# Reordering the tail of the pipelined step on three engines (PE masks and row transposes, ACT SiLU and decay rows, DVE off-diagonal scaling) with an added activation-table warm-up

A Trainium2 kernel in raw Bass, reviewed for correctness before it was run.

## The reference

~~~python
import numpy as np
import jax
import jax.numpy as jnp
def _softmax(x, axis=-1):
    return jax.nn.softmax(x, axis=axis)
def _gelu(x):
    return jax.nn.gelu(x, approximate=True)
def _silu(x):
    return jax.nn.silu(x)
def _sigmoid(x):
    return jax.nn.sigmoid(x)
def _layernorm(x, axis=-1, eps=1e-05):
    m = jnp.mean(x, axis=axis, keepdims=True)
    v = jnp.var(x, axis=axis, keepdims=True)
    return (x - m) / jnp.sqrt(v + eps)
def _scatter_add(tgt, idx, src, axis=0):
    return tgt.at[idx].add(src)
def _segment_sum(src, seg, n):
    return jax.ops.segment_sum(src, seg, n)
kernel_name = 'mk_recurrent_d1_jaxref_r8_b4e00b'
def setup_inputs(seed: int=0):
    np.random.seed(seed)
    _w = jnp.asarray
    def _L0_attn_setup():
        import jax, jax.numpy as jnp
        import numpy as np
        D_MODEL = 128
        STATE = 64
        HEADS = 8
        EXPAND = 2
        INNER = EXPAND * D_MODEL
        HEAD_DIM = INNER // HEADS
        PROJ_OUT = 2 * INNER + 2 * STATE + HEADS
        BATCH, SEQ = (2, 128)
        EPS = 1e-05
        def _layer_norm(x, gamma, beta):
            mu = jnp.mean(x, axis=-1, keepdims=True)
            xc = x - mu
            var = jnp.mean(xc * xc, axis=-1, keepdims=True)
            return xc * jax.lax.rsqrt(var + EPS) * gamma + beta
        def _mamba2(u, W_in, b_in, A_log, D_skip, dt_bias, W_out, b_out):
            B, L, _ = u.shape
            zxbcdt = u @ W_in + b_in
            z = zxbcdt[..., :INNER]
            xs = zxbcdt[..., INNER:2 * INNER].reshape(B, L, HEADS, HEAD_DIM)
            Bm = zxbcdt[..., 2 * INNER:2 * INNER + STATE]
            Cm = zxbcdt[..., 2 * INNER + STATE:2 * INNER + 2 * STATE]
            dt = jax.nn.softplus(zxbcdt[..., 2 * INNER + 2 * STATE:] + dt_bias)
            A = -jnp.exp(A_log)
            decay = jnp.exp(dt * A)
            dtx = dt[..., None] * xs
            def step(h, inp):
                dec_t, dtx_t, B_t, C_t = inp
                h = dec_t[:, :, None, None] * h + dtx_t[..., None] * B_t[:, None, None, :]
                y = jnp.einsum('bhpn,bn->bhp', h, C_t)
                return (h, y)
            h0 = jnp.zeros((B, HEADS, HEAD_DIM, STATE), u.dtype)
            scan_in = (jnp.moveaxis(decay, 1, 0), jnp.moveaxis(dtx, 1, 0), jnp.moveaxis(Bm, 1, 0), jnp.moveaxis(Cm, 1, 0))
            _, ys = jax.lax.scan(step, h0, scan_in)
            y = jnp.moveaxis(ys, 0, 1)
            y = y + D_skip[None, None, :, None] * xs
            y = y.reshape(B, L, INNER) * jax.nn.silu(z)
            return y @ W_out + b_out
        key = jax.random.key(seed)
        ks = jax.random.split(key, 6)
        g = lambda k, shape, sc: jax.random.normal(k, shape, jnp.float32) * sc
        return {'input_tensor': jax.random.normal(ks[0], (BATCH, SEQ, D_MODEL), jnp.float32), 'ln_gamma': jnp.ones((D_MODEL,), jnp.float32), 'ln_beta': jnp.zeros((D_MODEL,), jnp.float32), 'W_in': g(ks[1], (D_MODEL, PROJ_OUT), 0.02), 'b_in': jnp.zeros((PROJ_OUT,), jnp.float32), 'A_log': jnp.log(jnp.arange(1, HEADS + 1, dtype=jnp.float32)), 'D_skip': jnp.ones((HEADS,), jnp.float32), 'dt_bias': g(ks[2], (HEADS,), 0.1), 'W_out': g(ks[3], (INNER, D_MODEL), 0.02), 'b_out': jnp.zeros((D_MODEL,), jnp.float32)}
    _L0_attn_in = _L0_attn_setup()
    def _L0_ffn_setup():
        import jax, jax.numpy as jnp
        import numpy as np
        DIM = 128
        def _reference_tuple_inner(x, W_r, W_k, W_v, mu_r, mu_k):
            B, T, C = x.shape
            x_prev = jnp.concatenate([jnp.zeros((B, 1, C), x.dtype), x[:, :-1, :]], axis=1)
            xr = mu_r * x + (1.0 - mu_r) * x_prev
            xk = mu_k * x + (1.0 - mu_k) * x_prev
            r = jax.nn.sigmoid(jnp.einsum('btc,dc->btd', xr, W_r))
            k = jnp.einsum('btc,dc->btd', xk, W_k)
            k_act = jnp.square(jax.nn.relu(k))
            out = r * jnp.einsum('btc,dc->btd', k_act, W_v)
            new_state = x[:, -1, :]
            return (out, new_state)
        key = jax.random.key(seed)
        ks = jax.random.split(key, 6)
        B, T, C = (8, 256, DIM)
        x = jax.random.normal(ks[0], (B, T, C), dtype=jnp.float32)
        s = 1.0 / np.sqrt(C)
        W_r = jax.random.uniform(ks[1], (C, C), jnp.float32, -s, s)
        W_k = jax.random.uniform(ks[2], (C, C), jnp.float32, -s, s)
        W_v = jax.random.uniform(ks[3], (C, C), jnp.float32, -s, s)
        mu_r = jax.random.uniform(ks[4], (C,), jnp.float32)
        mu_k = jax.random.uniform(ks[5], (C,), jnp.float32)
        return {'x': x, 'W_r': W_r, 'W_k': W_k, 'W_v': W_v, 'mu_r': mu_r, 'mu_k': mu_k}
    _L0_ffn_in = _L0_ffn_setup()
    _d = {'L0_attn_input_tensor': _L0_attn_in['input_tensor'], 'L0_attn_ln_gamma': _L0_attn_in['ln_gamma'], 'L0_attn_ln_beta': _L0_attn_in['ln_beta'], 'L0_attn_W_in': _L0_attn_in['W_in'], 'L0_attn_b_in': _L0_attn_in['b_in'], 'L0_attn_A_log': _L0_attn_in['A_log'], 'L0_attn_D_skip': _L0_attn_in['D_skip'], 'L0_attn_dt_bias': _L0_attn_in['dt_bias'], 'L0_attn_W_out': _L0_attn_in['W_out'], 'L0_attn_b_out': _L0_attn_in['b_out'], 'L0_ffn_W_r': _L0_ffn_in['W_r'], 'L0_ffn_W_k': _L0_ffn_in['W_k'], 'L0_ffn_W_v': _L0_ffn_in['W_v'], 'L0_ffn_mu_r': _L0_ffn_in['mu_r'], 'L0_ffn_mu_k': _L0_ffn_in['mu_k']}
    _x0 = _d['L0_attn_input_tensor']
    _d['L0_attn_input_tensor'] = jax.random.normal(jax.random.fold_in(jax.random.key(seed), 1), (32, 256, 128), dtype=_x0.dtype)
    del _x0
    return _d
def reference(L0_attn_input_tensor, L0_attn_ln_gamma, L0_attn_ln_beta, L0_attn_W_in, L0_attn_b_in, L0_attn_A_log, L0_attn_D_skip, L0_attn_dt_bias, L0_attn_W_out, L0_attn_b_out, L0_ffn_W_r, L0_ffn_W_k, L0_ffn_W_v, L0_ffn_mu_r, L0_ffn_mu_k):
    def _L0_attn_ref(input_tensor, ln_gamma, ln_beta, W_in, b_in, A_log, D_skip, dt_bias, W_out, b_out):
        import jax, jax.numpy as jnp
        import numpy as np
        D_MODEL = 128
        STATE = 64
        HEADS = 8
        EXPAND = 2
        INNER = EXPAND * D_MODEL
        HEAD_DIM = INNER // HEADS
        PROJ_OUT = 2 * INNER + 2 * STATE + HEADS
        BATCH, SEQ = (2, 128)
        EPS = 1e-05
        def _layer_norm(x, gamma, beta):
            mu = jnp.mean(x, axis=-1, keepdims=True)
            xc = x - mu
            var = jnp.mean(xc * xc, axis=-1, keepdims=True)
            return xc * jax.lax.rsqrt(var + EPS) * gamma + beta
        def _mamba2(u, W_in, b_in, A_log, D_skip, dt_bias, W_out, b_out):
            B, L, _ = u.shape
            zxbcdt = u @ W_in + b_in
            z = zxbcdt[..., :INNER]
            xs = zxbcdt[..., INNER:2 * INNER].reshape(B, L, HEADS, HEAD_DIM)
            Bm = zxbcdt[..., 2 * INNER:2 * INNER + STATE]
            Cm = zxbcdt[..., 2 * INNER + STATE:2 * INNER + 2 * STATE]
            dt = jax.nn.softplus(zxbcdt[..., 2 * INNER + 2 * STATE:] + dt_bias)
            A = -jnp.exp(A_log)
            decay = jnp.exp(dt * A)
            dtx = dt[..., None] * xs
            def step(h, inp):
                dec_t, dtx_t, B_t, C_t = inp
                h = dec_t[:, :, None, None] * h + dtx_t[..., None] * B_t[:, None, None, :]
                y = jnp.einsum('bhpn,bn->bhp', h, C_t)
                return (h, y)
            h0 = jnp.zeros((B, HEADS, HEAD_DIM, STATE), u.dtype)
            scan_in = (jnp.moveaxis(decay, 1, 0), jnp.moveaxis(dtx, 1, 0), jnp.moveaxis(Bm, 1, 0), jnp.moveaxis(Cm, 1, 0))
            _, ys = jax.lax.scan(step, h0, scan_in)
            y = jnp.moveaxis(ys, 0, 1)
            y = y + D_skip[None, None, :, None] * xs
            y = y.reshape(B, L, INNER) * jax.nn.silu(z)
            return y @ W_out + b_out
        normed = _layer_norm(input_tensor, ln_gamma, ln_beta)
        out = _mamba2(normed, W_in, b_in, A_log, D_skip, dt_bias, W_out, b_out)
        return input_tensor + out
    def _L0_ffn_ref(x, W_r, W_k, W_v, mu_r, mu_k):
        import jax, jax.numpy as jnp
        import numpy as np
        DIM = 128
        def _reference_tuple_inner(x, W_r, W_k, W_v, mu_r, mu_k):
            B, T, C = x.shape
            x_prev = jnp.concatenate([jnp.zeros((B, 1, C), x.dtype), x[:, :-1, :]], axis=1)
            xr = mu_r * x + (1.0 - mu_r) * x_prev
            xk = mu_k * x + (1.0 - mu_k) * x_prev
            r = jax.nn.sigmoid(jnp.einsum('btc,dc->btd', xr, W_r))
            k = jnp.einsum('btc,dc->btd', xk, W_k)
            k_act = jnp.square(jax.nn.relu(k))
            out = r * jnp.einsum('btc,dc->btd', k_act, W_v)
            new_state = x[:, -1, :]
            return (out, new_state)
        return _reference_tuple_inner(x, W_r, W_k, W_v, mu_r, mu_k)[0]
    x = L0_attn_input_tensor
    xn = _layernorm(x, axis=-1)
    s = _L0_attn_ref(xn, L0_attn_ln_gamma, L0_attn_ln_beta, L0_attn_W_in, L0_attn_b_in, L0_attn_A_log, L0_attn_D_skip, L0_attn_dt_bias, L0_attn_W_out, L0_attn_b_out)
    g = _silu(_L0_ffn_ref(xn, L0_ffn_W_r, L0_ffn_W_k, L0_ffn_W_v, L0_ffn_mu_r, L0_ffn_mu_k))
    x = x + s * g
    return x
_drawn_inputs = setup_inputs
def setup_inputs(seed=0):
    import zlib
    import numpy as np
    out = dict(_drawn_inputs(seed))
    spreads = {'L0_attn_ln_gamma': (1.0, 0.6),
     'L0_attn_ln_beta': (0.0, 0.8),
     'L0_attn_b_in': (0.0, 0.8),
     'L0_attn_D_skip': (1.0, 0.6),
     'L0_attn_b_out': (0.0, 0.8)}
    factors = {'L0_attn_W_in': 8.0,
     'L0_attn_A_log': 8.0,
     'L0_attn_dt_bias': 8.0,
     'L0_attn_W_out': 8.0,
     'L0_ffn_W_r': 6.275,
     'L0_ffn_mu_r': 8.0}
    for name, (base, spread) in spreads.items():
        noise = np.random.default_rng([zlib.crc32(name.encode()), seed]).standard_normal(out[name].shape)
        drawn = base * np.exp(spread * noise) if base else spread * noise
        out[name] = jnp.asarray(drawn.astype(out[name].dtype))
    for name, factor in factors.items():
        out[name] = (out[name] * factor).astype(out[name].dtype)
    return out
~~~

## The kernel before

This version passed the check below.

Parts that the change does not touch are left out, as marked.

~~~python
from contextlib import ExitStack
import numpy as np
import concourse.bass as bass
from concourse import mybir
P = 128
F32 = mybir.dt.float32
BF16 = mybir.dt.bfloat16
ALU = mybir.AluOpType
ACT = mybir.ActivationFunctionType
BATCH, SEQ, D = 32, 256, 128
HEADS, HEAD_DIM, STATE = 8, 32, 64
INNER = HEADS * HEAD_DIM
TILES = 4
SEQS = TILES * P // SEQ
GROUPS = BATCH * SEQ // (TILES * P)
TOK = TILES * P
XD = INNER + HEADS
EPS = 1e-5
LOG1P_DEG = 8
SLOTS = 4
POOL_HEADS = (1, 3, 5)
DVE_HEADS = tuple(h for h in range(HEADS) if h not in POOL_HEADS)
HALVES = INNER // P
C_GAMMA, C_BETA, C_MUR, C_MUK, C_BZ, C_BBC, C_BXS, C_DSK, C_RESET = 0, 1, 2, 3, 4, 6, 7, 9, 11
NCOL = 12
R_BXD, R_DTB, R_ALOG, R_BOUT, R_DROW = 0, XD, XD + HEADS, XD + 2 * HEADS, XD + 2 * HEADS + D
NROW = XD + 3 * HEADS + D
BIAS_ROWS = 96
W_Z, W_XD, W_BC, W_K, W_R, W_V, W_O = 0, INNER, INNER + XD, INNER + XD + P, INNER + XD + 2 * P, INNER + XD + 3 * P, INNER + XD + 4 * P
NW = W_O + HALVES * D
def log1p_coefficients():
    n = LOG1P_DEG + 1
    x = 0.5 + 0.5 * np.cos((np.arange(n) + 0.5) * np.pi / n)
    return [float(c) for c in np.polynomial.Polynomial.fit(x, np.log1p(x) / x, LOG1P_DEG, domain=[0, 1], window=[0, 1]).coef]
def build(nc, x, weights, cols, rows, f32_consts, bf16_consts, out):
    coef = log1p_coefficients()
    x_tiles = x.rearrange("(n p) d -> p n d", p=P)
    out_tiles = out.rearrange("(n p) d -> p n d", p=P)
    with ExitStack() as ctx:
        def sb(name, shape, dt=F32):
            return ctx.enter_context(nc.sbuf_tensor(name, shape, dt))
        def sem(name):
            return ctx.enter_context(nc.semaphore(name))
        def pair(name, shape, dt=F32):
            return [sb(f"{name}{i}", shape, dt) for i in range(2)]
        wraw = sb("wraw", [P, NW])
        colc = sb("colc", [P, NCOL])
        rowc = sb("rowc", [P, NROW])
        fc = sb("fc", [P, TOK])
        eye4 = fc[:, :]
        eye = fc[:, 0:P]
        bc = sb("bc", [P, 4 * P + HEADS * P + HALVES * P], BF16)
        eye_b = bc[:, 0:P]
        upto_b = bc[:, P:2 * P]
        after_b = bc[:, 2 * P:3 * P]
        sel_head = bc[0:24, 3 * P:3 * P + HEADS * P].rearrange("k (h m) -> k h m", h=HEADS)
        sel_half = bc[0:24, 3 * P + HEADS * P:3 * P + HEADS * P + INNER].rearrange("k (c m) -> k c m", c=HALVES)
        share_b = bc[0:BIAS_ROWS, 3 * P + HEADS * P + INNER:]
        w_in = sb("w_in", [P, W_K])
        w_skip = sb("w_skip", [P, INNER])
        w_v = sb("w_v", [P, D])
        row_parts = sb("row_parts", [BIAS_ROWS, XD + D], BF16)
        row_rest = sb("row_rest", [BIAS_ROWS, XD + D])
        bias_col = sb("bias_col", [P, 5])
        bias_xd = sb("bias_xd", [P, XD])
        exp_warm = sb("exp_warm", [P, 1])
        neg_a = sb("neg_a", [P, HEADS])
        x_all = sb("x_all", [P, GROUPS * TILES, D])
        stats = sb("stats", [P, TILES, 6])
        mean, m_gap, m_gap2, q_sum, q_all = (sb(n, [P, TILES]) for n in ("mean", "m_gap", "m_gap2", "q_sum", "q_all"))
        variances = sb("variances", [P, 2, TILES])
        minus_half = sb("minus_half", [P, 2, TILES])
        rstd = sb("rstd", [P, 2, TILES])
        xc = sb("xc", [P, TILES, D])
        xn = pair("xn", [P, TILES, D])
        uh = sb("uh", [P, TILES, D])
        xn_t = sb("xn_t", [P, SEQS, SEQ + 1])
        u_t = pair("u_t", [P, TOK])
        diff = sb("diff", [P, SEQS, SEQ])
        xr_t = sb("xr_t", [P, SEQS, SEQ])
        xk_t = sb("xk_t", [P, SEQS, SEQ])
        k_relu = sb("k_relu", [P, TOK])
        k_act = sb("k_act", [P, TOK])
        z_silu = pair("z_silu", [P, HALVES, TOK])
        b_t = sb("b_t", [STATE, TOK])
        c_t = sb("c_t", [STATE, TOK])
        xs_dt = sb("xs_dt", [P, TILES, XD])
        dt_abs = sb("dt_abs", [P, TILES, HEADS])
        dt_exp = sb("dt_exp", [P, TILES, HEADS])
        poly = sb("poly", [P, 2, TILES, HEADS])
        dt = sb("dt", [P, TILES, HEADS])
        dt_a = sb("dt_a", [P, TILES, HEADS])
        dt_a_rest = sb("dt_a_rest", [P, TILES, HEADS])
        dt_a_parts = sb("dt_a_parts", [P, 3, TILES, HEADS], BF16)
        decays = sb("decays", [P, 4 + 2 * SEQS, HEADS])
        decays_rest = sb("decays_rest", [P, 4 + SEQS, HEADS])
        decay_parts = sb("decay_parts", [P, 4 + SEQS, 32], BF16)
        zeros = sb("zeros", [P, 4 + SEQS, HEADS])
        decay_rows = pair("decay_rows", [32, (4 + SEQS) * P], BF16)
        dtx = pair("dtx", [P, TILES, INNER])
        dtx_r = pair("dtx_r", [P, SEQS, INNER])
        g_diag = pair("g_diag", [P, TILES, P])
        g_off = pair("g_off", [P, SEQS, P])
        masks = sb("masks", [P, SLOTS, TOK])
        p_bc = sb("p_bc", [P, HALVES, SEQS, P])
        y_off = sb("y_off", [P, HALVES, SEQS, P])
        y_sum = sb("y_sum", [P, HALVES, SEQS, P])
        yz = sb("yz", [P, HALVES, TOK])
        r_tanh = sb("r_tanh", [P, TOK])
        rkv = sb("rkv", [P, TOK])
        gate = pair("gate", [P, TOK])
        gated_xn = sb("gated_xn", [P, TILES, D])
        gated_out = sb("gated_out", [P, TOK])
        front = [ctx.enter_context(nc.psum_tensor(f"front{i}", [P, 512], F32)) for i in range(3)]
        bcast = [ctx.enter_context(nc.psum_tensor(f"bcast{i}", [P, 512], F32)) for i in range(2)]
        y_ps = [ctx.enter_context(nc.psum_tensor(f"y_ps{i}", [P, 512], F32)) for i in range(2)]
        misc = ctx.enter_context(nc.psum_tensor("misc", [P, 512], F32))
        rows_ps = front[0][0:32, 0:(4 + SEQS) * P // 2].bitcast(BF16)
        x_in = [sem("x_in0"), sem("x_in1")]
        consts_in = sem("consts_in")
        stored = sem("stored")
        setup_pe, setup_dve, setup_act, setup_pool = sem("setup_pe"), sem("setup_dve"), sem("setup_act"), sem("setup_pool")
        norm_chain = sem("norm_chain")
        var_ready = sem("var_ready")
        xc_ready = sem("xc_ready")
        xn_ready = sem("xn_ready")
        xnt_ps, ut_ps = sem("xnt_ps"), sem("ut_ps")
        xnt_ready, ut_ready = sem("xnt_ready"), sem("ut_ready")
        diff_ready = sem("diff_ready")
        xr_ready, xk_ready = sem("xr_ready"), sem("xk_ready")
        xs_ps = sem("xs_ps")
        xs_taken = sem("xs_taken")
        z_ps = sem("z_ps")
        z_done = sem("z_done")
        bc_ps = sem("bc_ps")
        bc_ready = sem("bc_ready")
# ... lines 137 to 200 left out
        def _(pe):
# ... lines 202 to 214 left out
            def project_xs(p, t):
                mm(front[(2 - t) % 3][:, 0:XD], share_b, row_parts[:, 0:XD], start=True, stop=False)
                mm(front[(2 - t) % 3][:, 0:XD], u_t[p][:, t * P:(t + 1) * P], w_in[:, W_XD:W_XD + XD],
                   start=False, stop=True).then_inc(xs_ps, 1)
            def apply_mask(b, p, h):
                if h in POOL_HEADS:
                    pe.wait_ge(mask_pool, b * len(POOL_HEADS) + (POOL_HEADS.index(h) + 1))
# ... lines 222 to 228 left out
            def transpose_inputs(g, p):
                pe.wait_ge(xn_ready, g * 8 + 8)
                after(pe, g_off_ready, g * 2 - 1)
                for t in range(TILES):
                    last = nc.tensor.transpose(front[2][:, t * P:(t + 1) * P], uh[:, t, :], eye)
                last.then_inc(ut_ps, 1)
                after(pe, g_off_ready, g * 2)
                for t in range(TILES):
                    last = nc.tensor.transpose(front[1][:, t * P:(t + 1) * P], xn[p][:, t, :], eye)
                last.then_inc(xnt_ps, 1)
            transpose_inputs(0, 0)
            def step(s, p, full=False):
                n, f, b, o = (True,) * 4 if full else (s + 1 < GROUPS, s < GROUPS, 1 <= s <= GROUPS, s >= 2)
                g, gb, go, pb = s, s - 1, s - 2, 1 - p
                if f:
                    pe.wait_ge(ut_ready, g + 1)
                    after(pe, z_done, g * 2 - 1)
                    project_xs(p, 0)
                    pe.wait_ge(xnt_ready, g + 1)
                    after(pe, z_done, g * 2)
                    project_xs(p, 1)
                if b:
# ... lines 251 to 266 left out
                if b:
                    pe.wait_ge(dtx_ready, gb + 1)
                    apply_mask(gb, pb, 0)
                if f:
                    pe.wait_ge(xs_taken, g * 4 + 2)
                    mm(front[1][:, :], w_in[:, W_BC:W_BC + P], u_t[p][:, :], start=True, stop=True).then_inc(bc_ps, 1)
                if b:
                    spread(gb, pb, 3)
# ... lines 275 to 286 left out
                if f:
                    pe.wait_ge(xs_taken, g * 4 + 3)
                    pe.wait_ge(xk_ready, g + 1)
                    mm(front[0][:, :], wraw[:, W_K:W_K + P], xk_t[:, :, :], start=True, stop=True).then_inc(k_ps, 1)
                if b:
                    apply_mask(gb, pb, 1)
                    spread(gb, pb, 4)
                if f:
                    pe.wait_ge(xs_taken, g * 4 + 4)
                    pe.wait_ge(bc_ready, g * 2 + 2)
                    for q in range(SEQS):
                        a = q * SEQ
                        mm(front[2 - q][:, 0:SEQ], b_t[:, a:a + P], c_t[:, a:a + SEQ], start=True, stop=True)
                        mm(front[2 - q][:, SEQ:SEQ + P], b_t[:, a + P:a + SEQ], c_t[:, a + P:a + SEQ],
                           start=True, stop=True).then_inc(g_ps, 1)
                if b:
                    apply_mask(gb, pb, 2)
                    if o:
                        pe.wait_ge(gated_out_ready, go + 1)
                    for c in range(HALVES):
                        last = mm(misc[:, c * 2 * P:(c + 1) * 2 * P], sel_half[:, c, :], decay_rows[pb][0:24, TOK:TOK + SEQS * P],
                                  start=True, stop=True)
                    last.then_inc(p_ps, 1)
                if f:
                    pe.wait_ge(xr_ready, g + 1)
                    pe.wait_ge(k_relu_ready, g + 1)
                    for t in range(TILES):
                        last = mm(front[0][:, t * P:(t + 1) * P], xr_t[:, t // 2, (t % 2) * P:(t % 2 + 1) * P],
                                  wraw[:, W_R:W_R + P], start=True, stop=True)
                    last.then_inc(r_ps, 1)
                if b:
                    spread(gb, pb, 5)
                    apply_mask(gb, pb, 3)
                    pe.wait_ge(p_ready, gb + 1)
                    pe.wait_ge(dtx_r_ready, gb + 1)
                    pe.wait_ge(g_off_ready, gb * 2 + 2)
                    for c in range(HALVES):
                        for q in range(SEQS):
                            last = mm(misc[:, (c * SEQS + q) * P:(c * SEQS + q + 1) * P], dtx_r[pb][:, q, c * P:(c + 1) * P],
                                      g_off[pb][:, q, :], start=True, stop=True)
                    last.then_inc(off_ps, 1)
                    apply_mask(gb, pb, 4)
                    spread(gb, pb, 6)
                if n:
                    transpose_inputs(g + 1, 1 - p)
                if f:
                    if b:
                        pe.wait_ge(off_ready, gb + 1)
                    pe.wait_ge(k_act_ready, g + 1)
                    for t in range(TILES):
                        last = mm(misc[:, t * P:(t + 1) * P], k_act[:, t * P:(t + 1) * P], w_v[:, :], start=True, stop=True)
                    last.then_inc(v_ps, 1)
                    pe.wait_ge(r_tanh_ready, g + 1)
                    pe.wait_ge(dt_parts_ready, g + 1)
                    for m, (mask, t0) in enumerate(((upto_b, 1), (after_b, 0))):
                        for part in range(3):
                            last = mm(front[0][:, m * 16:m * 16 + 16], mask, dt_a_parts[:, part, t0:TILES:2, :],
                                      start=(part == 0), stop=(part == 2))
                    last.then_inc(sums_ps, 1)
                    if n:
                        pe.wait_ge(ut_ready, g + 2)
                    else:
                        pe.wait_ge(g_off_ready, g * 2 + 1)
                    mm(front[2][:, :], w_in[:, W_Z:W_Z + P], u_t[p][:, :], start=True, stop=True).then_inc(z_ps, 1)
                if b:
                    spread(gb, pb, 7)
                    apply_mask(gb, pb, 5)
                if f:
                    if n:
                        pe.wait_ge(xnt_ready, g + 2)
                    else:
                        pe.wait_ge(g_off_ready, g * 2 + 2)
                    mm(front[1][:, :], w_in[:, W_Z + P:W_Z + 2 * P], u_t[p][:, :], start=True, stop=True).then_inc(z_ps, 1)
                if b:
                    apply_mask(gb, pb, 6)
                    apply_mask(gb, pb, 7)
                if f:
                    pe.wait_ge(parts_ready, g + 1)
                    pe.wait_ge(decays_ready, g * 2 + 2)
                    for t in range(TILES + SEQS):
                        last = nc.tensor.transpose(rows_ps[:, t * P:(t + 1) * P], decay_parts[:, t, :], eye_b)
                    last.then_inc(rows_done, 1)
            steps(pe, step)
        @block.scalar
        def _(act):
            fn = nc.scalar.activation
            act.wait_ge(consts_in, 80)
            fn(neg_a[:, :], rowc[:, R_ALOG:R_ALOG + HEADS], ACT.Exp).then_inc(setup_act, 1)
            act.wait_ge(setup_dve, 2)
            def normalise(g, p):
                act.wait_ge(xc_ready, g * 2 + 2)
                after(act, xnt_ps, g)
                after(act, ut_ps, g)
                after(act, gated_xn_ready, g - 1)
                for kind, dst in ((1, uh), (0, xn[p])):
                    for t in range(TILES):
                        fn(dst[:, t, :], xc[:, t, :], ACT.Copy, scale=rstd[:, kind, t:t + 1]).then_inc(xn_ready, 1)
            def inputs_transposed(g, p):
                act.wait_ge(ut_ps, g + 1)
                after(act, skip_done, g - 1)
                fn(u_t[p][:, :], front[2][:, :], ACT.Copy).then_inc(ut_ready, 1)
                act.wait_ge(xnt_ps, g + 1)
                after(act, xk_ready, g)
                after(act, xr_ready, g)
                fn(xn_t[:, :, 1:SEQ + 1], front[1][:, :].rearrange("p (q t) -> p q t", q=SEQS), ACT.Copy).then_inc(xnt_ready, 1)
            normalise(0, 0)
            inputs_transposed(0, 0)
            def step(s, p, full=False):
                n, f, b = (True,) * 3 if full else (s + 1 < GROUPS, s < GROUPS, 1 <= s <= GROUPS)
                g, gb = s, s - 1
                if f:
                    after(act, dtx_ready, g)
                    for t in range(TILES):
                        act.wait_ge(xs_ps, g * 4 + t + 1)
                        fn(xs_dt[:, t, :], front[(2 - t) % 3][:, 0:XD], ACT.Copy).then_inc(xs_taken, 1)
                    act.wait_ge(xs_taken, g * 4 + 4)
                    after(act, dt_ready, g)
                    fn(dt_abs[:, :, :], xs_dt[:, :, INNER:XD], ACT.Abs).then_inc(dt_abs_ready, 1)
                    act.wait_ge(dt_abs_ready, g + 1)
                    fn(dt_exp[:, :, :], dt_abs[:, :, :], ACT.Exp, scale=-1.0).then_inc(dt_exp_ready, 1)
                    act.wait_ge(bc_ps, g + 1)
                    after(act, g_ps, g * 2)
                    fn(b_t[:, :], front[1][0:STATE, :], ACT.Identity, bias=bias_col[0:STATE, 2:3]).then_inc(bc_ready, 1)
                    fn(c_t[:, :], front[1][STATE:P, :], ACT.Identity, bias=bias_col[STATE:P, 2:3]).then_inc(bc_ready, 1)
                    act.wait_ge(k_ps, g + 1)
                    fn(k_relu[:, :], front[0][:, :], ACT.Relu).then_inc(k_relu_ready, 1)
                    after(act, mask_dve, (g - 1) * len(DVE_HEADS))
                    after(act, mask_pool, (g - 1) * len(POOL_HEADS))
                    after(act, off_ps, g - 1)
                    for q in range(SEQS):
                        act.wait_ge(g_ps, g * 2 + q + 1)
                        products = front[2 - q][:, :].rearrange("p (t i) -> p t i", i=SEQ)
                        fn(g_diag[p][:, 2 * q:2 * q + 2, :], products[:, :, 0:P], ACT.Copy).then_inc(g_diag_ready, 1)
                        fn(g_off[p][:, q, :], products[:, 0, P:SEQ], ACT.Copy).then_inc(g_off_ready, 1)
                if b:
                    act.wait_ge(p_ps, gb + 1)
                    after(act, off_ready, gb)
                    fn(p_bc[:, :, :, :], misc[:, :].rearrange("p (c q t) -> p c q t", c=HALVES, q=SEQS), ACT.Copy).then_inc(p_ready, 1)
                if n:
                    normalise(g + 1, 1 - p)
                if f:
                    act.wait_ge(k_relu_ready, g + 1)
                    after(act, v_ps, g)
                    fn(k_act[:, :], k_relu[:, :], ACT.Square).then_inc(k_act_ready, 1)
                    act.wait_ge(r_ps, g + 1)
                    after(act, rkv_ready, g)
                    fn(r_tanh[:, :], front[0][:, :], ACT.Tanh, scale=0.5).then_inc(r_tanh_ready, 1)
                if n:
                    inputs_transposed(g + 1, 1 - p)
                if f:
                    act.wait_ge(dt_a_ready, g + 1)
                    after(act, parts_ready, g)
                    after(act, dtx_r_ready, g)
                    fn(decays[:, 0:TILES, :], dt_a[:, :, :], ACT.Exp, bias=colc[:, C_RESET:C_RESET + 1]).then_inc(decays_ready, 1)
                    act.wait_ge(sums_ps, g + 1)
                    fn(decays[:, TILES:TILES + 2 * SEQS, :], front[0][:, 0:32].rearrange("p (t h) -> p t h", h=HEADS),
                       ACT.Exp).then_inc(decays_ready, 1)
                    after(act, yz_second_ready, g - 1)
                    act.wait_ge(z_ps, g * 2 + 1)
                    fn(z_silu[p][:, 0, :], front[2][:, :], ACT.Silu, bias=bias_col[:, 0:1]).then_inc(z_done, 1)
                    act.wait_ge(rows_done, g + 1)
                    after(act, bcast_ps, (g - 1) * 8)
                    after(act, p_ps, g - 1)
                    fn(decay_rows[p][:, :], rows_ps, ACT.Copy).then_inc(rows_ready, 1)
                    act.wait_ge(z_ps, g * 2 + 2)
                    fn(z_silu[p][:, 1, :], front[1][:, :], ACT.Silu, bias=bias_col[:, 1:2]).then_inc(z_done, 1)
                    act.wait_ge(rkv_ready, g + 1)
                    after(act, gated_out_ready, g - 1)
                    fn(gate[p][:, :], rkv[:, :], ACT.Silu).then_inc(gate_ready, 1)
                    if n:
                        fn(exp_warm[:, :], neg_a[:, 0:1], ACT.Exp)
            steps(act, step)
        @block.gpsimd
        def _(pool):
            tt = nc.gpsimd.tensor_tensor
            nc.gpsimd.memset(xn_t[:, :, 0:1], 0.0)
            nc.gpsimd.memset(zeros[:, :, :], 0.0)
            nc.gpsimd.memset(decay_parts[:, :, 24:32], 0.0)
            nc.gpsimd.memset(minus_half[:, :, :], -0.5).then_inc(setup_pool, 1)
            pool.wait_ge(setup_pool, 1)
            pool.wait_ge(consts_in, 80)
            def per_tile(column):
                return column.unsqueeze(2).to_broadcast([P, TILES, D])
            def normalise(g):
                pool.wait_ge(var_ready, g * 2 + 2)
                at = bass.ds(g * TILES, TILES)
                after(pool, xn_ready, g * 8)
                tt(rstd[:, :, :], variances[:, :, :], minus_half[:, :, :], ALU.pow).then_inc(xc_ready, 1)
                tt(xc[:, :, :], x_all[:, at, :], per_tile(mean[:, :]), ALU.subtract).then_inc(xc_ready, 1)
            def mask_head(b, p, h):
                pool.wait_ge(scan_done, b * 8 + h + 1)
                pool.wait_ge(g_diag_ready, b * 2 + 2)
                tt(masks[:, h % SLOTS, :], masks[:, h % SLOTS, :], g_diag[p][:, :, :].rearrange("p t i -> p (t i)"),
                   ALU.mult).then_inc(mask_pool, 1)
            def difference(g):
                pool.wait_ge(xnt_ready, g + 1)
                after(pool, xk_ready, g)
                after(pool, xr_ready, g)
                tt(diff[:, :, :], xn_t[:, :, 1:SEQ + 1], xn_t[:, :, 0:SEQ], ALU.subtract).then_inc(diff_ready, 1)
            pool.wait_ge(setup_dve, 2)
            normalise(0)
            difference(0)
            def step(s, p, full=False):
                n, f, b, o = (True,) * 4 if full else (s + 1 < GROUPS, s < GROUPS, 1 <= s <= GROUPS, s >= 2)
                g, gb, go, pb = s, s - 1, s - 2, 1 - p
                if o:
                    pool.wait_ge(y_sum_ready, go * 2 + 2)
                    pool.wait_ge(z_done, go * 2 + 2)
                    after(pool, out_ps, go)
                    for c in range(HALVES):
                        at = yz[:, c, :].rearrange("p (q a i) -> p q a i", q=SEQS, a=2)[:, :, 1, :]
                        z = z_silu[p][:, c, :].rearrange("p (q a i) -> p q a i", q=SEQS, a=2)[:, :, 1, :]
                        last = tt(at, y_sum[:, c, :, :], z, ALU.mult)
                    last.then_inc(yz_second_ready, 1)
                if b:
                    pool.wait_ge(gate_ready, gb + 1)
                    tt(gated_xn[:, :, :], xn[pb][:, :, :], gate[pb][:, :].rearrange("p (t d) -> p t d", d=D),
                       ALU.mult).then_inc(gated_xn_ready, 1)
                    mask_head(gb, pb, 1)
                if n:
                    normalise(g + 1)
                if b:
                    mask_head(gb, pb, 3)
                    pool.wait_ge(gated_xn_ready, gb + 1)
                    x_b = x_all[:, bass.ds(gb * TILES, TILES), :]
                    tt(x_b, gated_xn[:, :, :], x_b, ALU.add).then_inc(residual_ready, 1)
                if f:
                    pool.wait_ge(dt_ready, g + 1)
                    after(pool, y_done, (g - 1) * 8)
                    for t in range(TILES):
                        last = tt(dtx[p][:, t, :].rearrange("p (h e) -> p h e", h=HEADS),
                                  xs_dt[:, t, 0:INNER].rearrange("p (h e) -> p h e", h=HEADS),
                                  dt[:, t, :].unsqueeze(2).to_broadcast([P, HEADS, HEAD_DIM]), ALU.mult)
                    last.then_inc(dtx_ready, 1)
                if b:
                    mask_head(gb, pb, 5)
                if f:
                    pool.wait_ge(decays_ready, g * 2 + 2)
                    after(pool, rows_done, g)
# ... lines 526 to 545 left out
        def _(dve):
            v = nc.vector
            SETUP = 28
# ... lines 549 to 556 left out
            dve.wait_ge(setup_pe, 1)
            v.tensor_tensor(bias_col[:, :], misc[:, 0:5], colc[:, C_BZ:C_BZ + 5], ALU.add).then_inc(dt_chain, 1)
            v.tensor_tensor(bias_xd[:, :], misc[:, P:P + XD], rowc[:, R_BXD:R_BXD + XD], ALU.add).then_inc(dt_chain, 1)
            dve.wait_ge(dt_chain, 3)
            v.tensor_tensor(bias_col[:, 3:5], bias_col[:, 3:5], colc[:, C_DSK:C_DSK + 2], ALU.mult)
            v.tensor_tensor(bias_xd[:, INNER:XD], bias_xd[:, INNER:XD], rowc[:, R_DTB:R_DTB + HEADS], ALU.add).then_inc(dt_chain, 1)
            dve.wait_ge(dt_chain, 4)
# ... lines 564 to 581 left out
            dve.wait_ge(setup_act, 1)
            v.tensor_scalar(neg_a[:, :], neg_a[:, :], -1.0, None, ALU.mult).then_inc(setup_dve, 1)
            dve.wait_ge(setup_dve, 2)
            def norm_stats(g, i, t):
# ... lines 586 to 604 left out
            def norm_variances(g):
                dve.wait_ge(norm_chain, g * 9 + 9)
                v.tensor_scalar(variances[:, 0, :], q_all[:, :], 1.0 / D, EPS, ALU.mult, ALU.add).then_inc(var_ready, 1)
                v.tensor_scalar(variances[:, 1, :], q_all[:, :], (1.0 + EPS) / D, EPS * EPS, ALU.mult, ALU.add).then_inc(var_ready, 1)
            def scan(b, h):
                dve.wait_ge(bcast_ps, b * 8 + h + 1)
                after(dve, y_done, b * 8 + (h + 1 - SLOTS))
# ... lines 612 to 631 left out
            def dt_decay(g):
                dve.wait_ge(dt_ready, g + 1)
                after(dve, decays_ready, g * 2)
                v.tensor_tensor(dt_a[:, :, :], dt[:, :, :], neg_a[:, :].unsqueeze(1).to_broadcast([P, TILES, HEADS]),
                                ALU.mult).then_inc(dt_a_ready, 1)
            def dt_part(g, n):
# ... lines 638 to 655 left out
            def read_y(b, p):
                dve.wait_ge(y_done, b * 8 + 8)
                dve.wait_ge(off_ready, b + 1)
                dve.wait_ge(z_done, b * 2 + 2)
                after(dve, out_ps, b)
                after(dve, yz_second_ready, b)
                for c in range(HALVES):
                    y = y_ps[c][:, :].rearrange("p (q a i) -> p q a i", q=SEQS, a=2)
                    z = z_silu[p][:, c, :].rearrange("p (q a i) -> p q a i", q=SEQS, a=2)
                    dst = yz[:, c, :].rearrange("p (q a i) -> p q a i", q=SEQS, a=2)
                    v.scalar_tensor_tensor(out=y_sum[:, c, :, :], in0=y[:, :, 1, :], scalar=bias_col[:, 3 + c:4 + c],
                                           in1=y_off[:, c, :, :], op0=ALU.add, op1=ALU.add).then_inc(y_sum_ready, 1)
                    v.scalar_tensor_tensor(out=dst[:, :, 0, :], in0=y[:, :, 0, :], scalar=bias_col[:, 3 + c:4 + c],
                                           in1=z[:, :, 0, :], op0=ALU.add, op1=ALU.mult).then_inc(yz_first_ready, 1)
            def gate_output(o, p):
# ... lines 671 to 673 left out
            def add_residual(o):
# ... lines 675 to 677 left out
                v.tensor_tensor(x_o, gated_out[:, :].rearrange("p (t d) -> p t d", d=D), x_o, ALU.add).then_inc(final_ready, 1)
            def scale_off(b):
                dve.wait_ge(off_ps, b + 1)
                dve.wait_ge(p_ready, b + 1)
# ... lines 682 to 687 left out
                v.scalar_tensor_tensor(out=rkv[:, :], in0=r_tanh[:, :], scalar=1.0, in1=misc[:, :],
                                       op0=ALU.add, op1=ALU.mult).then_inc(rkv_ready, 1)
            for t in range(TILES):
                norm_stats(0, 0, t)
            norm_gaps(0)
            norm_mean(0)
            norm_deviations(0)
            norm_variances(0)
            def step(s, p, full=False):
                n, f, b, o = (True,) * 4 if full else (s + 1 < GROUPS, s < GROUPS, 1 <= s <= GROUPS, s >= 2)
                g, gb, go, pb = s, s - 1, s - 2, 1 - p
                if b:
                    scan(gb, 0)
                if n:
                    norm_stats(g + 1, 1 - p, 0)
                    norm_stats(g + 1, 1 - p, 1)
                if b:
                    scan(gb, 1)
                    mask_head(gb, pb, 0)
                if n:
                    norm_stats(g + 1, 1 - p, 2)
                    norm_stats(g + 1, 1 - p, 3)
                if f:
                    mix(g, C_MUK, xk_t, xk_ready, k_ps)
                if n:
                    norm_gaps(g + 1)
                if b:
                    scan(gb, 2)
                if n:
                    norm_mean(g + 1)
                if f:
                    log1p(g, 8)
                if b:
                    mask_head(gb, pb, 2)
                if n:
                    norm_deviations(g + 1)
                if f:
                    log1p(g, 7)
                if b:
                    scan(gb, 3)
                if n:
                    norm_variances(g + 1)
                if f:
                    log1p(g, 6)
                    log1p(g, 5)
                    mix(g, C_MUR, xr_t, xr_ready, r_ps)
                    log1p(g, 4)
                    log1p(g, 3)
                if o:
                    gate_output(go, p)
                if f:
                    log1p(g, 2)
                    log1p(g, 1)
                if b:
                    scan(gb, 4)
                if f:
                    log1p(g, 0)
                    dt_value(g)
                if b:
                    mask_head(gb, pb, 4)
                if f:
                    dt_decay(g)
                    dt_part(g, 0)
                if o:
                    add_residual(go)
                if f:
                    dt_part(g, 1)
                if b:
                    scale_off(gb)
                if f:
                    dt_part(g, 2)
                    dt_part(g, 3)
                if b:
                    scan(gb, 5)
                    scan(gb, 6)
                    mask_head(gb, pb, 6)
                if f:
                    multiply_rkv(g)
                if b:
                    scan(gb, 7)
                    mask_head(gb, pb, 7)
                    read_y(gb, pb)
            steps(dve, step)
def constants():
    k, m = np.indices((P, P))
    f32 = np.tile(np.eye(P), (1, TILES)).astype(np.float32)
    row = np.arange(P)[:, None]
    real = row < 24
    head_of = np.where(real, row % HEADS, -1)
    sel_head = np.concatenate([np.repeat(head_of == h, P, axis=1) for h in range(HEADS)], axis=1)
    sel_half = head_of == (np.arange(INNER) // HEAD_DIM)[None, :]
    b16 = np.concatenate([k == m, k <= m, k > m, sel_head, sel_half, np.full((P, P), 1 / 32)], axis=1)
    return f32, b16.astype(mybir.dt.np(BF16))
def kernel(L0_attn_input_tensor, L0_attn_ln_gamma, L0_attn_ln_beta, L0_attn_W_in, L0_attn_b_in, L0_attn_A_log, L0_attn_D_skip,
           L0_attn_dt_bias, L0_attn_W_out, L0_attn_b_out, L0_ffn_W_r, L0_ffn_W_k, L0_ffn_W_v, L0_ffn_mu_r, L0_ffn_mu_k):
    import concourse.bacc as bacc
    from concourse.bass_utils import run_bass_kernel_spmd
    x = np.ascontiguousarray(np.asarray(L0_attn_input_tensor)).reshape(BATCH * SEQ, D)
    w_in, b_in = np.asarray(L0_attn_W_in), np.asarray(L0_attn_b_in)
    z, xs, bc_, dt = slice(0, INNER), slice(INNER, 2 * INNER), slice(2 * INNER, 2 * INNER + 2 * STATE), slice(2 * INNER + 2 * STATE, None)
    w_out = np.asarray(L0_attn_W_out)
    weights = np.concatenate([w_in[:, z], w_in[:, xs], w_in[:, dt], w_in[:, bc_], np.asarray(L0_ffn_W_k).T, np.asarray(L0_ffn_W_r).T,
                              np.asarray(L0_ffn_W_v).T] + [w_out[c * P:(c + 1) * P] for c in range(HALVES)], axis=1)
    reset = np.zeros(P, np.float32)
    reset[0] = -30000.0
    skip = np.repeat(np.asarray(L0_attn_D_skip), HEAD_DIM)
    cols = np.stack([np.asarray(L0_attn_ln_gamma), np.asarray(L0_attn_ln_beta), np.asarray(L0_ffn_mu_r), np.asarray(L0_ffn_mu_k),
                     b_in[0:P], b_in[P:2 * P], b_in[bc_], b_in[xs][:P], b_in[xs][P:], skip[:P], skip[P:], reset], axis=1)
    row = np.concatenate([b_in[xs], b_in[dt], np.asarray(L0_attn_dt_bias), np.asarray(L0_attn_A_log), np.asarray(L0_attn_b_out),
                          np.asarray(L0_attn_D_skip)])
    rows = np.tile(row[None, :], (P, 1))
    f32_consts, bf16_consts = constants()
    arrays = {"x": x, "weights": weights, "cols": cols, "rows": rows, "f32_consts": f32_consts, "bf16_consts": bf16_consts}
    arrays = {k: np.ascontiguousarray(a) for k, a in arrays.items()}
    nc = bacc.Bacc("TRN2", target_bir_lowering=False, num_devices=1)
    args = [nc.dram_tensor(n, list(a.shape), mybir.dt.from_np(a.dtype), kind="ExternalInput").ap() for n, a in arrays.items()]
    out = nc.dram_tensor("out", [BATCH * SEQ, D], F32, kind="ExternalOutput").ap()
    build(nc, *args, out)
    result = run_bass_kernel_spmd(nc, [arrays], core_ids=[0])
    return result.results[0]["out"].reshape(BATCH, SEQ, D)
~~~

## The change

The change tightens the end of each pipelined step. PE transposes the decay rows before it applies the last head's mask. ACT evaluates both z SiLUs back to back before copying the decay rows, and a one-column dummy SiLU pulls the table switch ahead of the wait on the z projection. DVE runs the scan of head 5 before the off-diagonal scaling, so that the mask chain is fed sooner.

~~~diff
--- before.py
+++ after.py
@@ -62,9 +62,9 @@
         row_parts = sb("row_parts", [BIAS_ROWS, XD + D], BF16)
         row_rest = sb("row_rest", [BIAS_ROWS, XD + D])
         bias_col = sb("bias_col", [P, 5])
         bias_xd = sb("bias_xd", [P, XD])
-        exp_warm = sb("exp_warm", [P, 1])
+        table_warm = sb("table_warm", [P, 1])
         neg_a = sb("neg_a", [P, HEADS])
         x_all = sb("x_all", [P, GROUPS * TILES, D])
         stats = sb("stats", [P, TILES, 6])
         mean, m_gap, m_gap2, q_sum, q_all = (sb(n, [P, TILES]) for n in ("mean", "m_gap", "m_gap2", "q_sum", "q_all"))
@@ -358,15 +358,16 @@
                         pe.wait_ge(g_off_ready, g * 2 + 2)
                     mm(front[1][:, :], w_in[:, W_Z + P:W_Z + 2 * P], u_t[p][:, :], start=True, stop=True).then_inc(z_ps, 1)
                 if b:
                     apply_mask(gb, pb, 6)
-                    apply_mask(gb, pb, 7)
                 if f:
                     pe.wait_ge(parts_ready, g + 1)
                     pe.wait_ge(decays_ready, g * 2 + 2)
                     for t in range(TILES + SEQS):
                         last = nc.tensor.transpose(rows_ps[:, t * P:(t + 1) * P], decay_parts[:, t, :], eye_b)
                     last.then_inc(rows_done, 1)
+                if b:
+                    apply_mask(gb, pb, 7)
             steps(pe, step)
         @block.scalar
         def _(act):
             fn = nc.scalar.activation
@@ -441,21 +442,22 @@
                     act.wait_ge(sums_ps, g + 1)
                     fn(decays[:, TILES:TILES + 2 * SEQS, :], front[0][:, 0:32].rearrange("p (t h) -> p t h", h=HEADS),
                        ACT.Exp).then_inc(decays_ready, 1)
                     after(act, yz_second_ready, g - 1)
+                    fn(table_warm[:, :], neg_a[:, 0:1], ACT.Silu)
                     act.wait_ge(z_ps, g * 2 + 1)
                     fn(z_silu[p][:, 0, :], front[2][:, :], ACT.Silu, bias=bias_col[:, 0:1]).then_inc(z_done, 1)
+                    act.wait_ge(z_ps, g * 2 + 2)
+                    fn(z_silu[p][:, 1, :], front[1][:, :], ACT.Silu, bias=bias_col[:, 1:2]).then_inc(z_done, 1)
                     act.wait_ge(rows_done, g + 1)
                     after(act, bcast_ps, (g - 1) * 8)
                     after(act, p_ps, g - 1)
                     fn(decay_rows[p][:, :], rows_ps, ACT.Copy).then_inc(rows_ready, 1)
-                    act.wait_ge(z_ps, g * 2 + 2)
-                    fn(z_silu[p][:, 1, :], front[1][:, :], ACT.Silu, bias=bias_col[:, 1:2]).then_inc(z_done, 1)
                     act.wait_ge(rkv_ready, g + 1)
                     after(act, gated_out_ready, g - 1)
                     fn(gate[p][:, :], rkv[:, :], ACT.Silu).then_inc(gate_ready, 1)
                     if n:
-                        fn(exp_warm[:, :], neg_a[:, 0:1], ACT.Exp)
+                        fn(table_warm[:, :], neg_a[:, 0:1], ACT.Exp)
             steps(act, step)
         @block.gpsimd
         def _(pool):
             tt = nc.gpsimd.tensor_tensor
@@ -752,14 +754,14 @@
                     add_residual(go)
                 if f:
                     dt_part(g, 1)
                 if b:
-                    scale_off(gb)
+                    scan(gb, 5)
                 if f:
                     dt_part(g, 2)
                     dt_part(g, 3)
                 if b:
-                    scan(gb, 5)
+                    scale_off(gb)
                     scan(gb, 6)
                     mask_head(gb, pb, 6)
                 if f:
                     multiply_rkv(g)
~~~

## The check

The check is the build for the chip, then a run in the instruction-level simulator with its race detector on. The run must end, and the outputs must be finite and agree with the reference within bounds. The ways it can end:

A. it passes
B. a data race: two accesses to the same memory (SBUF, PSUM or DRAM) that nothing orders, a PSUM bank conflict among them
C. a semaphore race: a wait that different increments can meet, or an increment or clear that is not ordered with a wait and can change what the wait sees
D. deadlock or hang: instructions wait on each other for ever, whether the build finds the cycle, the simulator stops, or the run times out
E. NaN or inf turns up in an output or on the way
F. wrong values: finite, but they differ from the reference by more than the check allows
G. a read of memory that was never written or still holds another tile's data, or an access out of bounds
H. the build refuses the kernel: no space, an operand or instruction that the hardware rules do not allow, or a check of the builder such as low-precision accumulation
I. the chip stops the program with an error

## The review, before the run

**PSUM bank front[0], the place that lost an implied order.** PE writes `rows_ps`, which lies in front[0], and ACT copies it to `decay_rows[p]`. Before the change, `z_done` reaching 2g+2 also meant this copy was finished. Now the second SiLU comes first, so PE's `after(pe, z_done, g * 2)` no longer covers the copy. The next writer of front[0] is `project_xs(p, 2)`, since (2-2)%3 = 0, and it lies in omitted lines.

Only `rows_ready` can protect that write. At step s = GROUPS, `f` is false and none of the z_done waits shown at the head of the step is issued. Head 0's spread must therefore wait on `rows_ready` itself. The omitted section opens with `if b:`, and DVE starts the step with `scan(gb, 0)`, so that wait most likely precedes `project_xs(p, 2)`. This is likely but not visible.

**front[1] and front[2].** The second z matmul waits for `xnt_ready` g+2 when `n` holds, otherwise `g_off_ready` 2g+2. Its SiLU waits for `z_ps` 2g+2. The next writes wait for z_done 2g+1 (front[2]) and 2g+2 (front[1]). Both are still correct.

**PE order.** The transposes need `parts_ready` g+1 and `decays_ready` 2g+2.
- Pool makes the parts after its mask 5 and after `decays_ready`. Its visible y_done wait is (g-1)*8, which is group g-2, so it does not need head 7 of gb.
- ACT's exponentials need `sums_ps`, issued earlier on PE.
- DVE's mask 7 needs spread 7, y_done gb*8+4 and `multiply_rkv`, all fed by earlier PE work.

No cycle appears. Mask 7 still raises y_done to gb*8+8 before `read_y`. It accumulates in a y_ps bank, while the transposes write front[0]. By the Trainium skill's PSUM page, a start flag clears bits only in its own bank, so the open y sum survives.

**ACT order.** z_ps 2g+2 is issued on PE before the row transposes, so waiting for it first cannot block `rows_done`. For z_silu[p], the pool reader of group g-2 is covered by `after(act, yz_second_ready, g - 1)`. The DVE reader of its second half finished in step s-1. PE reaches the z matmuls of step s only after masks that depend on later DVE work, so z_ps covers that read too.

**DVE order.** Scan 5 waits for bcast_ps gb*8+6 and y_done gb*8+2. Spread 5 and mask 1 precede the off matmuls on PE and need nothing from `scale_off`. Mask slot 5%4 = 1 is free once y_done reaches gb*8+2. `scale_off` still waits for `off_ps` and `p_ready`, and PE still waits for `off_ready` before overwriting misc with the v matmul. Scans stay in order 0 to 7 and DVE masks in order 0, 2, 4, 6, 7, so every count keeps its meaning.

**table_warm.** ACT now writes it twice in a step, SiLU then Exp, and neither write increments a semaphore. The waits between them depend on ACT work older than the SiLU, so no semaphore proves that the first write has landed. The previous single write per step was covered by ACT's own `xs_taken` wait in the next step.

The tile has no reader. ACT is a strict FIFO according to the skill's tensor engine page, and four activations lie between the writes. A detector that asks for a semaphore on every same-engine overwrite would object; one that trusts in-order writes would not. This place deserves the least trust.

**Values and operands.** neg_a column 0 is -exp(0) = -1, because log(1)*8 = 0. SiLU and Exp of it are finite. neg_a is ready after `act.wait_ge(setup_dve, 2)`. SiLU without a bias is already used for `gate`. The arithmetic of the outputs does not change, and the renamed tile has the same size.

Chances: A 73%, B 17%, C 2%, D 4%, E 1%, F 1%, G 1%, H 1%, I 0%.

Forecast: A.

## The result

The version failed with a data race.

~~~text
RaceCondition: Single-core race (core 0)
WRITE(table_warm) without proper synchronization with prior op WRITE(table_warm) which is Activation instruction #39, but this WRITE is only synchronized with Activation instructions through #38.
Prior Instruction I-1246 : ACT Activation out=[dt.float32@table_warm_set:[[1, 128], [1, 1]]] in=[dt.float32@neg_a_set:[[8, 128], [1, 1]], 0, 1, 0] func=ActivationFunctionType.Silu 
Current Instruction I-1255 : ACT Activation out=[dt.float32@table_warm_set:[[1, 128], [1, 1]]] in=[dt.float32@neg_a_set:[[8, 128], [1, 1]], 0, 1, 0] func=ActivationFunctionType.Exp 
~~~

## The repair

A later version passed the same check. Against the failing version:

~~~diff
--- before.py
+++ after.py
@@ -57,19 +57,19 @@
         sel_half = bc[0:24, 3 * P + HEADS * P:3 * P + HEADS * P + INNER].rearrange("k (c m) -> k c m", c=HALVES)
         share_b = bc[0:BIAS_ROWS, 3 * P + HEADS * P + INNER:]
         w_in = sb("w_in", [P, W_K])
         w_skip = sb("w_skip", [P, INNER])
         w_v = sb("w_v", [P, D])
         row_parts = sb("row_parts", [BIAS_ROWS, XD + D], BF16)
         row_rest = sb("row_rest", [BIAS_ROWS, XD + D])
         bias_col = sb("bias_col", [P, 5])
         bias_xd = sb("bias_xd", [P, XD])
-        table_warm = sb("table_warm", [P, 1])
+        table_warm = sb("table_warm", [P, 2])
         neg_a = sb("neg_a", [P, HEADS])
         x_all = sb("x_all", [P, GROUPS * TILES, D])
         stats = sb("stats", [P, TILES, 6])
         mean, m_gap, m_gap2, q_sum, q_all = (sb(n, [P, TILES]) for n in ("mean", "m_gap", "m_gap2", "q_sum", "q_all"))
         variances = sb("variances", [P, 2, TILES])
         minus_half = sb("minus_half", [P, 2, TILES])
         rstd = sb("rstd", [P, 2, TILES])
         xc = sb("xc", [P, TILES, D])
         xn = pair("xn", [P, TILES, D])
@@ -437,32 +437,32 @@
                 if f:
                     act.wait_ge(dt_a_ready, g + 1)
                     after(act, parts_ready, g)
                     after(act, dtx_r_ready, g)
                     fn(decays[:, 0:TILES, :], dt_a[:, :, :], ACT.Exp, bias=colc[:, C_RESET:C_RESET + 1]).then_inc(decays_ready, 1)
                     act.wait_ge(sums_ps, g + 1)
                     fn(decays[:, TILES:TILES + 2 * SEQS, :], front[0][:, 0:32].rearrange("p (t h) -> p t h", h=HEADS),
                        ACT.Exp).then_inc(decays_ready, 1)
                     after(act, yz_second_ready, g - 1)
-                    fn(table_warm[:, :], neg_a[:, 0:1], ACT.Silu)
+                    fn(table_warm[:, 1:2], neg_a[:, 0:1], ACT.Silu)
                     act.wait_ge(z_ps, g * 2 + 1)
                     fn(z_silu[p][:, 0, :], front[2][:, :], ACT.Silu, bias=bias_col[:, 0:1]).then_inc(z_done, 1)
                     act.wait_ge(z_ps, g * 2 + 2)
                     fn(z_silu[p][:, 1, :], front[1][:, :], ACT.Silu, bias=bias_col[:, 1:2]).then_inc(z_done, 1)
                     act.wait_ge(rows_done, g + 1)
                     after(act, bcast_ps, (g - 1) * 8)
                     after(act, p_ps, g - 1)
                     fn(decay_rows[p][:, :], rows_ps, ACT.Copy).then_inc(rows_ready, 1)
                     act.wait_ge(rkv_ready, g + 1)
                     after(act, gated_out_ready, g - 1)
                     fn(gate[p][:, :], rkv[:, :], ACT.Silu).then_inc(gate_ready, 1)
                     if n:
-                        fn(table_warm[:, :], neg_a[:, 0:1], ACT.Exp)
+                        fn(table_warm[:, 0:1], neg_a[:, 0:1], ACT.Exp)
             steps(act, step)
         @block.gpsimd
         def _(pool):
             tt = nc.gpsimd.tensor_tensor
             nc.gpsimd.memset(xn_t[:, :, 0:1], 0.0)
             nc.gpsimd.memset(zeros[:, :, :], 0.0)
             nc.gpsimd.memset(decay_parts[:, :, 24:32], 0.0)
             nc.gpsimd.memset(minus_half[:, :, :], -0.5).then_inc(setup_pool, 1)
             pool.wait_ge(setup_pool, 1)
~~~

## Which parts matter

Each of these was run through the same check:

- only the part of the repair at lines 66 to 66 (from `table_warm = sb("table_warm", [P, 1])`) of the failing version: was refused by the build ("AssertionError: activation free size mismatch: AP[0] has 2 elements per partition, AP[1] has 1 elements per partition /   line 371, in build: @block.scalar /   line 460, in _: steps(act, step)")
- only the part of the repair at lines 446 to 446 (from `fn(table_warm[:, :], neg_a[:, 0:1], ACT.Silu)`) of the failing version: was refused by the build ("IndexError: slice (Some(1), Some(2), None) for dimension 1 is out of range [0, 1] for [128, 1] /   line 371, in build: @block.scalar /   line 460, in _: steps(act, step)")
- only the part of the repair at lines 459 to 459 (from `fn(table_warm[:, :], neg_a[:, 0:1], ACT.Exp)`) of the failing version: failed with a data race, as before
- the repair without its part at lines 66 to 66 (from `table_warm = sb("table_warm", [P, 1])`) of the failing version: was refused by the build ("IndexError: slice (Some(1), Some(2), None) for dimension 1 is out of range [0, 1] for [128, 1] /   line 371, in build: @block.scalar /   line 460, in _: steps(act, step)")
- the repair without its part at lines 446 to 446 (from `fn(table_warm[:, :], neg_a[:, 0:1], ACT.Silu)`) of the failing version: was refused by the build ("AssertionError: activation free size mismatch: AP[0] has 2 elements per partition, AP[1] has 1 elements per partition /   line 371, in build: @block.scalar /   line 460, in _: steps(act, step)")
- the repair without its part at lines 459 to 459 (from `fn(table_warm[:, :], neg_a[:, 0:1], ACT.Exp)`) of the failing version: was refused by the build ("AssertionError: activation free size mismatch: AP[0] has 2 elements per partition, AP[1] has 1 elements per partition /   line 371, in build: @block.scalar /   line 460, in _: steps(act, step)")

## Why

**The fault.** The change adds a second write of the one-column tile `table_warm` to ACT's step. The SiLU warm-up comes first:

`fn(table_warm[:, :], neg_a[:, 0:1], ACT.Silu)`

At the end of the same step comes the Exp warm-up that the old version already had under the name `exp_warm`:

`fn(table_warm[:, :], neg_a[:, 0:1], ACT.Exp)`

Both write the same 128 words. Neither carries a `then_inc`, and no wait between them can be met only after the first write has finished.

**The count.** ACT's activations can be counted from 1.
- Setup is #1, `normalise(0, 0)` is #2 to #9, and `inputs_transposed(0, 0)` is #10 and #11.
- In step 0, where `b` is false, the xs copies are #12 to #15, Abs and Exp #16 and #17, `b_t` and `c_t` #18 and #19, and Relu #20.
- The four `g_diag` and `g_off` copies are #21 to #24, the next `normalise` #25 to #32, Square and Tanh #33 and #34, and the next `inputs_transposed` #35 and #36.
- The two `decays` exponentials are #37 and #38. The SiLU warm-up is #39.
- The two z SiLUs, the `decay_rows` copy and `gate` are #40 to #43. The Exp warm-up is #44.

The tool names #39 as the prior write and says the later one is synchronized through #38. That bound follows from `rows_done`. PE raises it after `pe.wait_ge(decays_ready, g * 2 + 2)`, and the second `decays` activation, #38, makes that increment. The `z_ps` matmuls that ACT waits for rest, through PE's waits, on ACT work up to #36 at least and on nothing after the warm-up. `rkv_ready` is raised by DVE from `r_tanh` and the v product. In the tool's count a wait on an increment of #40 to #43 would cover #39, but ACT does not wait for any of them before #44.

The old single write per step was safe. In the next step ACT passes `act.wait_ge(xs_taken, g * 4 + 4)`, whose increments come from ACT copies issued after the previous Exp.

**The repair.** It widens the tile to `[P, 2]`, gives the SiLU column 1 and leaves the Exp column 0. The two writes of one step no longer share bytes. Each column is now written at most once per step, and the `xs_taken` wait separates one step's write from the next. This removes the overlap itself.

The runs of parts show that the three lines belong together.
- The wider tile alone is refused, because a two-element output meets a one-element input.
- The SiLU slice alone is out of range on a one-column tile.
- The Exp slice alone selects the same single column, and the race stays.
- Leaving out any one of the three lines is also refused.

The Exp slice fits the operand shape on the wider tile and also keeps the Exp off column 1. The separation of the bytes therefore needs the width and both slices.

**What has nothing to do with it.** The PE, ACT and DVE reorderings remain unchanged in the version that passes. They include the later copy out of `rows_ps` and the swap of `scan(gb, 5)` with `scale_off(gb)`. A separate tile for the SiLU, or a counted semaphore on it with an ACT wait before the Exp, should also work (not run).

## On a chip

No wrong output should follow on a chip. The diff renames every use of the tile, and all of them are the allocation and the two writes, so nothing reads whichever value lands last; this rests on the code. The Trainium skill's page "TensorE: Matmul & The Clock Gate" calls ACT's queue strict FIFO, but nothing shown measures two overlapping ACT writes without a semaphore.

## The review in hindsight

The review named the cause and chose another letter. It found that ACT "now writes it twice in a step", that neither write increments a semaphore, and that "no semaphore proves that the first write has landed". That is the tool's complaint, and the review called the place the least trustworthy.

The step that went wrong is "A detector that asks for a semaphore on every same-engine overwrite would object; one that trusts in-order writes would not." The question was left open, and the forecast then leaned on FIFO issue and on the tile having no reader. The detector takes neither as proof that the first write is complete before the second, and a race between two writes needs no reader.

The code pointed the other way. ACT waits on its own `dt_abs_ready` between the Abs and the Exp that reads its result, and DVE waits on its own `dt_chain` before it reads and rewrites part of `bias_col`. So the kernel does not take program order on ACT or DVE as completion. The review also saw that the old write was "covered by ACT's own `xs_taken` wait", and that is the test the new pair fails.

Its other worry, the `rows_ps` copy in front[0], did not fail: the repaired version keeps that order and passes.

## What to carry to other kernels

When a second write to a scratch tile is added, find the wait between the two writes that can be met only after the first has completed (or, on one engine, an explicit drain between them), even if both run on one engine other than PE and nothing reads the tile. An increment on a later instruction helps only if the engine of the second write waits for it, directly or through another engine, before that write. A dummy write for table warm-up is a write like any other to the race detector. Giving each such write its own bytes removes the overlap between them; check then that each repeats only across an explicit drain or a wait that can be met only after its previous write has completed, and, where the tile is widened, adjust every operand slice with it.
